# A change to a kernel

A Trainium2 kernel in raw Bass. Each change is traced through the code before it is run; then its result is given, and at the end why.

## The reference

~~~python
import numpy as np
import jax
import jax.numpy as jnp
def _softmax(x, axis=-1):
    return jax.nn.softmax(x, axis=axis)
def _gelu(x):
    return jax.nn.gelu(x, approximate=True)
def _silu(x):
    return jax.nn.silu(x)
def _sigmoid(x):
    return jax.nn.sigmoid(x)
def _layernorm(x, axis=-1, eps=1e-05):
    m = jnp.mean(x, axis=axis, keepdims=True)
    v = jnp.var(x, axis=axis, keepdims=True)
    return (x - m) / jnp.sqrt(v + eps)
def _scatter_add(tgt, idx, src, axis=0):
    return tgt.at[idx].add(src)
def _segment_sum(src, seg, n):
    return jax.ops.segment_sum(src, seg, n)
kernel_name = 'mk_seq_preln_d1_jaxref_r4_c6da50'
def setup_inputs(seed: int=0):
    np.random.seed(seed)
    _w = jnp.asarray
    def _L0_attn_setup():
        import jax, jax.numpy as jnp
        import numpy as np
        B, T, D = (4, 1024, 256)
        HD = 64
        H = D // HD
        C = 64
        key = jax.random.key(seed)
        k1, k2, k3 = jax.random.split(key, 3)
        out = jax.random.normal(k1, (B, T, D), jnp.float32)
        W_write = jax.random.normal(k2, (D, D), jnp.float32) * 0.03
        W_read = jax.random.normal(k3, (D, D), jnp.float32) * 0.03
        decay = jnp.full((H,), 4.6, jnp.float32)
        log_alpha = jnp.log(jnp.full((H,), 0.03, jnp.float32))
        return {'out': out, 'W_write': W_write, 'W_read': W_read, 'decay': decay, 'log_alpha': log_alpha}
    _L0_attn_in = _L0_attn_setup()
    def _L0_ffn_setup():
        import jax, jax.numpy as jnp
        import numpy as np
        NUM_EXPERTS = 8
        TOP_K = 2
        key = jax.random.key(seed)
        ks = jax.random.split(key, 6)
        B, S, D, F = (2, 512, 256, 1024)
        E = NUM_EXPERTS
        sd = 1.0 / np.sqrt(D)
        sf = 1.0 / np.sqrt(F)
        return {'x': jax.random.normal(ks[0], (B, S, D), dtype=jnp.float32), 'gate_w': jax.random.normal(ks[1], (E, D), dtype=jnp.float32) * sd, 'w1': jax.random.uniform(ks[2], (F, E, D), dtype=jnp.float32, minval=-sd, maxval=sd), 'b1': jax.random.uniform(ks[3], (E, F), dtype=jnp.float32, minval=-sd, maxval=sd), 'w2': jax.random.uniform(ks[4], (D, E, F), dtype=jnp.float32, minval=-sf, maxval=sf), 'b2': jax.random.uniform(ks[5], (E, D), dtype=jnp.float32, minval=-sf, maxval=sf)}
    _L0_ffn_in = _L0_ffn_setup()
    _d = {'L0_attn_out': _L0_attn_in['out'], 'L0_attn_W_write': _L0_attn_in['W_write'], 'L0_attn_W_read': _L0_attn_in['W_read'], 'L0_attn_decay': _L0_attn_in['decay'], 'L0_attn_log_alpha': _L0_attn_in['log_alpha'], 'L0_ffn_gate_w': _L0_ffn_in['gate_w'], 'L0_ffn_w1': _L0_ffn_in['w1'], 'L0_ffn_b1': _L0_ffn_in['b1'], 'L0_ffn_w2': _L0_ffn_in['w2'], 'L0_ffn_b2': _L0_ffn_in['b2']}
    _x0 = _d['L0_attn_out']
    _d['L0_attn_out'] = jax.random.normal(jax.random.fold_in(jax.random.key(seed), 1), (2, 2048, 256), dtype=_x0.dtype)
    del _x0
    return _d
def reference(L0_attn_out, L0_attn_W_write, L0_attn_W_read, L0_attn_decay, L0_attn_log_alpha, L0_ffn_gate_w, L0_ffn_w1, L0_ffn_b1, L0_ffn_w2, L0_ffn_b2):
    def _L0_attn_ref(out, W_write, W_read, decay, log_alpha):
        import jax, jax.numpy as jnp
        import numpy as np
        B, T, D = (4, 1024, 256)
        HD = 64
        H = D // HD
        C = 64
        Bb, Tt, Dd = out.shape
        d, Hh, Cc = (HD, D // HD, C)
        out32 = out.astype(jnp.float32)
        gamma = jax.nn.sigmoid(decay)
        log_gamma = jnp.log(gamma)
        v = (out32 @ W_write.T).reshape(Bb, Tt, Hh, d).transpose(0, 2, 1, 3)
        rk = out32.reshape(Bb, Tt, Hh, d).transpose(0, 2, 1, 3)
        wk = jnp.pad(rk[:, :, :-1], ((0, 0), (0, 0), (1, 0), (0, 0)))
        BH = Bb * Hh
        gamma_bh = jnp.tile(gamma, Bb)
        log_gamma_bh = jnp.tile(log_gamma, Bb)
        nC = Tt // Cc
        v_ch = v.reshape(BH, nC, Cc, d).transpose(1, 0, 2, 3)
        rk_ch = rk.reshape(BH, nC, Cc, d).transpose(1, 0, 2, 3)
        wk_ch = wk.reshape(BH, nC, Cc, d).transpose(1, 0, 2, 3)
        p = jnp.arange(Cc)
        diffs = jnp.clip(p[:, None] - 1 - p[None, :], 0)
        causal = p[:, None] > p[None, :]
        M = jnp.exp(diffs[None].astype(jnp.float32) * log_gamma_bh[:, None, None]) * causal[None]
        g_p = gamma_bh[:, None] ** p[None, :].astype(jnp.float32)
        g_w = gamma_bh[:, None] ** (Cc - 1 - p)[None, :].astype(jnp.float32)
        g_C = gamma_bh ** Cc
        def scan_fn(W, chunk):
            rk_c, wk_c, v_c = chunk
            inter = jnp.einsum('bij,bcj->bci', W, rk_c) * g_p[:, :, None]
            S = jnp.einsum('bcd,bkd->bck', rk_c, wk_c)
            intra = jnp.einsum('bck,bkd->bcd', S * M, v_c)
            W_new = g_C[:, None, None] * W + jnp.einsum('bci,bcj->bij', v_c * g_w[:, :, None], wk_c)
            return (W_new, inter + intra)
        W0 = jnp.zeros((BH, d, d), jnp.float32)
        _, reads = jax.lax.scan(scan_fn, W0, (rk_ch, wk_ch, v_ch))
        reads = reads.transpose(1, 0, 2, 3).reshape(Bb, Hh, Tt, d)
        alpha = jnp.exp(log_alpha)[None, :, None, None]
        reads = (alpha * reads).transpose(0, 2, 1, 3).reshape(Bb, Tt, Dd)
        return out + (reads @ W_read.T).astype(out.dtype)
    def _L0_ffn_ref(x, gate_w, w1, b1, w2, b2):
        import jax, jax.numpy as jnp
        import numpy as np
        NUM_EXPERTS = 8
        TOP_K = 2
        logits = jnp.einsum('bsd,ed->bse', x, gate_w)
        probs = jax.nn.softmax(logits, axis=-1)
        topk_probs, topk_idx = jax.lax.top_k(probs, TOP_K)
        oh = jax.nn.one_hot(topk_idx, NUM_EXPERTS, dtype=x.dtype)
        h = jnp.einsum('bsd,fed,bske->bskf', x, w1, oh)
        h = h + jnp.take(b1, topk_idx, axis=0)
        h = jax.nn.gelu(h)
        y = jnp.einsum('bskf,def,bske->bskd', h, w2, oh)
        y = y + jnp.take(b2, topk_idx, axis=0)
        out = jnp.sum(y * topk_probs[..., None], axis=-2)
        return out
    x = L0_attn_out
    x = x + _L0_attn_ref(_layernorm(x, axis=-1), L0_attn_W_write, L0_attn_W_read, L0_attn_decay, L0_attn_log_alpha)
    x = x + _L0_ffn_ref(_layernorm(x, axis=-1), L0_ffn_gate_w, L0_ffn_w1, L0_ffn_b1, L0_ffn_w2, L0_ffn_b2)
    return x
_drawn_inputs = setup_inputs
def setup_inputs(seed=0):
    import zlib
    import numpy as np
    out = dict(_drawn_inputs(seed))
    spreads = {'L0_attn_decay': (4.599999904632568, 0.2), 'L0_attn_log_alpha': (-3.5065579414367676, 0.2)}
    factors = {'L0_ffn_b1': 8.0, 'L0_ffn_b2': 8.0}
    for name, (base, spread) in spreads.items():
        noise = np.random.default_rng([zlib.crc32(name.encode()), seed]).standard_normal(out[name].shape)
        drawn = base * np.exp(spread * noise) if base else spread * noise
        out[name] = jnp.asarray(drawn.astype(out[name].dtype))
    for name, factor in factors.items():
        out[name] = (out[name] * factor).astype(out[name].dtype)
    return out
~~~

## The kernel

This version passes the check below. Parts that the changes do not touch are left out, as marked.

~~~python
from contextlib import ExitStack
import numpy as np
import concourse.bass as bass
from concourse import mybir
F32 = mybir.dt.float32
F16 = mybir.dt.float16
BF16 = mybir.dt.bfloat16
I32 = mybir.dt.int32
U32 = mybir.dt.uint32
ALU = mybir.AluOpType
ACT = mybir.ActivationFunctionType
AX = mybir.AxisListType
P = 128
B, T, D = 2, 2048, 256
H, HD = 4, 64
E, F = 8, 1024
KD = D // P
MF = F // P
NCH = T // P
TOK = B * T
EPS = 1e-5
TILE = 256
SQ = 32
NQ = P // SQ
CAP = TILE + TOK
HALF = TILE // 2
NW = -(-(2 * TOK - E * (TILE - 1)) // TILE)
NN = (2 * TOK - NW * TILE + E * (HALF - 1)) // HALF
NT = NW + NN
ROW = D + E + 1
WSCALE = 64.0
PIECE = 1024
NPIECE = E * 4
EW = 4 * 2 * PIECE
HIGH_LOW = ((0, 0), (0, 1), (1, 0))
LAG = 5
ROWS = 4
NE = 4
NF = NW - NE
WIDE = [i < NE or i % 2 == 0 for i in range(NT)]
assert NF == NN and sum(WIDE) == NW
GROUP = [sum(4 if w else 2 for w in WIDE[:i]) for i in range(NT + 1)]
UNIT = [sum(2 if w else 1 for w in WIDE[:i]) for i in range(NT + 1)]
NG = GROUP[NT]
GROUP_TILE = [i for i in range(NT) for _ in range(GROUP[i], GROUP[i + 1])]
STARTS = {GROUP[i]: i for i in range(2, NT)}
UNIT_TILE = [i for i in range(NT) for _ in range(UNIT[i], UNIT[i + 1])]
CONST = {}
# ... lines 49 to 54 left out
NCONST = _at
# ... lines 56 to 78 left out
def build(nc, x, w_write, w_read, decay, log_alpha, gate_w, experts, b1, b2, const, out):
    with ExitStack() as ctx:
        def sb(name, shape, dt=F32):
            return ctx.enter_context(nc.sbuf_tensor(name, shape, dt))
        def sem(name):
            return ctx.enter_context(nc.semaphore(name))
        sent = nc.dram_tensor("sent_rows", (E * CAP, ROW), F32, kind="Internal").ap()
# ... lines 86 to 89 left out
        def const_of(name, rows=P):
            a, w = CONST[name]
            return consts[0:rows, a:a + w]
        ident = const_of("ident")
        before = const_of("before")
        ident16 = sb("ident16", [P, P], F16)
        before16 = sb("before16", [P, P], BF16)
        ones16 = sb("ones16", [P, P], BF16)
        proj16 = sb("proj16", [P, 2, 2, KD * D], F16)
        wwT16 = proj16[:, :, 0].rearrange("p h (k d) -> p h k d", k=KD)
        wrT16 = proj16[:, :, 1].rearrange("p h (k d) -> p h k d", k=KD)
        gateT = sb("gateT", [P, KD, E])
        gam = sb("gam", [P, H])
        lng = sb("lng", [P, H + KD])
        alphas = sb("alphas", [P, H + KD])
        decayM = sb("decayM", [P, 2, KD, P])
        decayQ = sb("decayQ", [P, KD, P])
        decayK = sb("decayK", [P, H])
        decayC = sb("decayC", [P, KD])
        b1T = sb("b1T", [P, E, MF])
        minus_half = sb("minus_half", [P, 1])
        warm = sb("warm", [P, 1])
        zcol = sb("zcol", [P, B * KD, 1])
        base = sb("base", [P, E])
        token_i = sb("token_i", [P, 2 * NCH], I32)
        pad = sb("pad", [P, 2, ROW])
        tab = sb("tab", [P, 4 * E + 9 * NF])
        cmp, cmp2, cmp3 = (sb(n, [P, E * TOK // HALF]) for n in ("cmp", "cmp2", "cmp3"))
        tab_i = sb("tab_i", [P, 2 * NT], I32)
        tile_row_i = tab_i[:, 0:NT]
        tile_exp_i = tab_i[:, NT:2 * NT]
        tile_in = sb("tile_in", [P, 8, E + 1])
        b1_cur = sb("b1_cur", [P, 2, MF])
        gate_cur = sb("gate_cur", [P, 8])
        tileT = sb("tileT", [P, KD * TILE])
        ARENA = 13144
        arena = sb("arena", [P, ARENA])
        at = [0]
# ... lines 128 to 138 left out
        scores = carve(2 * H * P).rearrange("p (b s k t) -> p b s k t", b=2, s=2, k=KD)
        state = carve(B * KD * HD).rearrange("p (b k i) -> p b k i", b=2, k=KD)
        end_early = at[0]
        res = carve(4 * 2 * D)
# ... lines 143 to 149 left out
        at[0] = 0
# ... lines 151 to 187 left out
        psum = ctx.enter_context(nc.psum_tensor("psum", [P, 8, 512], F32))
# ... lines 189 to 196 left out
        ps_state = psum[:, 6, 0:B * KD * HD].rearrange("p (b k i) -> p b k i", b=2, k=KD)
# ... lines 198 to 204 left out
        setup_act = sem("setup_act")
        setup_dve = sem("setup_dve")
# ... lines 207 to 212 left out
        S = {n: sem(n) for n in (
# ... lines 214 to 232 left out
        def active(n, lag):
            return 0 <= n - lag < NCH
        def reached(eng, name, n):
            if n >= 0:
                eng.wait_ge(S[name], n + 1)
# ... lines 238 to 243 left out
        def stage_one(step):
            for n in range(NCH + 2):
                step(n)
# ... lines 247 to 250 left out
        def res_of(n):
            a = (n % 4) * (B * D)
            return res[:, a:a + B * D].rearrange("p (b d) -> p b d", b=B)
        def both(rows, n):
            return rows[0:B * T, :].rearrange("(b t) d -> t b d", b=B)[n * P:(n + 1) * P]
        def splits(n):
            return [2 * n, 2 * n + 1] if n < NCH else []
        def has(i):
            return 0 <= i < NT
# ... lines 260 to 274 left out
        def _(sp):
# ... lines 276 to 294 left out
            def step(n):
                par = n % 2
                if active(n + 1, 0) and n > 0:
                    load_x(n + 1, 1 - par)
                for j in splits(n + 1):
                    load_piece(j)
                if n in (4, 5):
                    sp.wait_ge(setup_dve, 18)
                    for e in range((n - 4) * E // 2, (n - 3) * E // 2):
                        sp.dma_start(sent[e * CAP:e * CAP + TILE, :].rearrange("(p c) w -> p (c w)", c=2),
                                     pad[:].rearrange("p c w -> p (c w)")).then_inc(pad_out, 16)
                    if n == 5:
                        sp.wait_ge(setup_pool, 3)
                        sp.dma_start(out[TOK:TOK + TILE, :].rearrange("(p c) d -> p (c d)", c=2),
                                     zrow).then_inc(zrow_out, 16)
                if n == NCH + 1:
                    sp.wait_ge(early_done, 1)
                    for m in range(NCH - LAG - ROWS, NCH - LAG):
                        scattered(sp, m)
                    for name in ("res_done", "xn_done", "keys_done", "xT_ps"):
                        reached(sp, name, NCH - 1)
                    load_rows(0)
                    load_rows(1)
                if active(n, 3):
                    m = n - 3
                    reached(sp, "x1_done", m)
                    if active(n, 1):
                        reached(sp, "res_done", m + 2)
                    sp.dma_start(both(out, m), res_of(m)).then_inc(x1_out[1 - par], 16)
# ... lines 324 to 355 left out
        def _(pool):
# ... lines 357 to 365 left out
            def step(n):
                par = n % 2
                if active(n, 5):
                    m = n - 5
                    if m == 0:
                        pool.wait_ge(setup_dve, 18)
                    scattered(pool, m - ROWS)
                    pool.tensor_copy(row[:, m % ROWS, :, ROW - 1].bitcast(I32),
                                     token_i[:, 2 * m:2 * m + 2]).then_inc(S["token_done"], 1)
                for lag, moments, ve, rs, shift, got, mid, end, last, used, ago in (
                        (0, moments1, ve1, rs1[par], shift1[par], "moments1_done", "ve1_done", "rs1_done",
                         "shift1_done", "res_done", 1),
                        (3, moments2, ve2, rs2, shift2, "moments2_done", "ve2_done", "rs2_done", "shift2_done",
                         "xm_done", 0)):
                    if active(n, lag):
                        m = n - lag
                        reached(pool, got, m)
                        reached(pool, used, m - ago - 1)
                        pool.tensor_scalar(ve, moments[:, :, 1], EPS, None, ALU.add)
                        pool.tensor_scalar(shift, moments[:, :, 0], -1.0, None, ALU.mult).then_inc(S[mid], 1)
                        reached(pool, mid, m)
                        pool.tensor_tensor(rs, ve, minus_half[:].to_broadcast([P, B]), ALU.pow).then_inc(S[end], 1)
                        reached(pool, end, m)
                        pool.tensor_tensor(shift, shift, rs, ALU.mult).then_inc(S[last], 1)
                if active(n, 0):
                    pool.tensor_scalar(gain1[par], rs1[par], 1.0, None, ALU.add).then_inc(S["gain1_done"], 1)
                if active(n, 5):
                    m = n - 5
                    for name in ("token_done", "xm_done", "gates_done", "slot_i_done"):
                        reached(pool, name, m)
                    for b in range(B):
                        for k in range(2):
                            at_bk = slot_i[:, m % ROWS, 2 * b + k:2 * b + k + 1]
                            pool.indirect_dma_start(
                                out=sent, out_offset=bass.IndirectOffsetOnAxis(ap=at_bk, axis=0),
                                in_=row[:, m % ROWS, b, :], in_offset=None).then_inc(row_out[m % ROWS], 16)
# ... lines 402 to 423 left out
        def _(a):
            a.wait_ge(decay_in, 32)
            a.activation(gam[:], gam[:], ACT.Exp, scale=-1.0).then_inc(setup_act, 1)
            a.wait_ge(setup_dve, 2)
            a.activation(lng[:, 0:H], gam[:], ACT.Ln).then_inc(setup_act, 1)
            a.wait_ge(setup_act, 2)
            a.wait_ge(const_in, 16)
            for h in range(H):
                a.activation(decayM[:, h % 2, h // 2, :], const_of("gap"), ACT.Exp, scale=lng[:, h:h + 1],
                             bias=alphas[:, h:h + 1])
            a.activation(decayK[:], lng[:, 0:H], ACT.Exp, scale=const_of("left")).then_inc(setup_act, 1)
            a.wait_ge(setup_dve, 6)
            for k in range(KD):
                a.activation(decayQ[:, k, :], const_of("index"), ACT.Exp, scale=lng[:, H + k:H + k + 1],
                             bias=alphas[:, H + k:H + k + 1]).then_inc(setup_act, 1)
            a.activation(decayC[:], lng[:, H:H + KD], ACT.Exp, scale=float(P)).then_inc(setup_act, 1)
            a.wait_ge(setup_act, 6)
            def split_high(j):
                a.wait_ge(w_in[j % 4], 16 * (j // 4 + 1))
                reached(a, "wlo_done", j - 1)
                a.activation(halves[:, j * 2 * PIECE:j * 2 * PIECE + PIECE], weights[:, (j + 1) * PIECE:(j + 2) * PIECE],
                             ACT.Copy, scale=WSCALE).then_inc(S["whi_done"], 1)
            def normed_transposed(m):
                reached(a, "mT_ps", m)
                reached(a, "logit_ps", m - 1)
                a.activation(xmT.rearrange("p b k t -> p (b k t)"), ps_mT.rearrange("p b k t -> p (b k t)"),
                             ACT.Copy).then_inc(S["mT_done"], 1)
            def high_tile(i):
                came(a, "turned_done", i)
                came(a, "h_ps", GROUP[max(i - 1, 0)] - 1)
                n = rows_of(i)
                a.activation(turned[:, i % 2, 0, :, 0:n].rearrange("p k (g t) -> p k g t", t=SQ),
                             tileT[:, 0:KD * n].rearrange("p (g k t) -> p k g t", k=KD, t=SQ),
                             ACT.Copy).then_inc(S2["thi_done"], 1)
            def exponential(m):
                reached(a, "shifted_done", m)
                a.activation(shifted, shifted, ACT.Exp).then_inc(S["exp_done"], 1)
            def normalise(m):
                reached(a, "shift2_done", m)
                if m < 2:
                    a.wait_ge(setup_dve, 14)
                scattered(a, m - ROWS)
                for b in range(B):
                    last = a.activation(row[:, m % ROWS, b, 0:D], res_of(m)[:, b], ACT.Identity, scale=rs2[:, b:b + 1],
                                        bias=shift2[:, b:b + 1])
                last.then_inc(S["xm_done"], 1)
            def chunk_keys(m):
                s = m % 2
                reached(a, "xn_done", m)
                reached(a, "state_ps", m - 2)
                for h in range(H):
                    d = slice(h * HD, (h + 1) * HD)
                    last = a.activation(keys[:, s, :, d], xn[:, s, :, d], ACT.Copy,
                                        scale=decayK[:, h:h + 1])
                last.then_inc(S["keys_done"], 1)
            def chunk_values(m):
                reached(a, "val_ps", m)
                reached(a, "state_ps", m - 1)
                reached(a, "read_ps", m - 1)
                a.activation(vals, ps_val, ACT.Copy, scale=1.0 / WSCALE).then_inc(S["val_done"], 1)
            def chunk_normalise(m):
                s = m % 2
                reached(a, "shift1_done", m)
                reached(a, "xT_ps", m - 2)
                for b in range(B):
                    last = a.activation(xn[:, s, b], xt[:, s, b], ACT.Identity, scale=rs1[s][:, b:b + 1],
                                        bias=shift1[s][:, b:b + 1])
                last.then_inc(S["xn_done"], 1)
            def reads_high(m):
                s = m % 2
                reached(a, "read_ps", m)
                reached(a, "proj_ps", m - 1)
                reached(a, "readlo_done", m - 1)
                a.activation(readsT[:, 0, s, :, :, 1:P + 1].rearrange("p b k t -> p (b k) t"),
                             ps_read.rearrange("p b k t -> p (b k) t"), ACT.Copy)
                a.activation(readsT[:, 0, 1 - s, :, :, 0:1].rearrange("p b k t -> p (b k) t"),
                             ps_read[:, :, :, P - 1:P].rearrange("p b k t -> p (b k) t"),
                             ACT.Copy).then_inc(S["read_done"], 1)
            def chunk_high(m):
                s = m % 2
                reached(a, "xT_ps", m)
                reached(a, "score_ps", m - 2)
                reached(a, "val_ps", m - 2)
                a.activation(xnT[:, 0, s, :, :, 0:P].rearrange("p b k t -> p (b k) t"),
                             ps_xT.rearrange("p b k t -> p (b k) t"), ACT.Copy).then_inc(S["xT_done"], 1)
            def last_column(m):
                if m < NCH:
                    reached(a, "xT_ps", m)
                reached(a, "read_ps", m - 3)
                s = (m - 1) % 2
                for k in range(KD):
                    src = zcol[:, 0:B] if m == NCH else ps_xT[:, :, k, 0:1]
                    a.activation(queries[:, s, :, k, P - 1:P], src, ACT.Copy, scale=decayQ[:, k, P - 1:P])
                src = zcol[:] if m == NCH else ps_xT[:, :, :, 0:1].rearrange("p b k t -> p (b k) t")
                a.activation(xnT[:, 0, s, :, :, P:P + 1].rearrange("p b k t -> p (b k) t"), src,
                             ACT.Copy).then_inc(S["xcol_done"], 1)
            def chunk_residual(m):
                s = m % 2
                reached(a, "gain1_done", m)
                loaded(a, x1_out[s], m - 4, s)
                for b in range(B):
                    last = a.activation(res_of(m)[:, b], xt[:, s, b], ACT.Identity, scale=gain1[s][:, b:b + 1],
                                        bias=shift1[s][:, b:b + 1])
                last.then_inc(S["res_done"], 1)
            def step(n):
                if n == 1:
                    a.wait_ge(proj_in, 32)
                    a.activation(proj16[:, 0].rearrange("p w c -> p (w c)"), proj_words.rearrange("p w c -> p (w c)"),
                                 ACT.Copy, scale=WSCALE).then_inc(setup_act, 1)
                if 1 < n <= NCH + 1:
                    last_column(n - 1)
                if active(n, 1):
                    chunk_high(n - 1)
                for j in splits(n)[0:1]:
                    split_high(j)
                if active(n, 1):
                    chunk_residual(n - 1)
                if active(n, 5):
                    exponential(n - 5)
                if active(n, 4):
                    normed_transposed(n - 4)
                if active(n, 2):
                    chunk_values(n - 2)
                for j in splits(n)[1:2]:
                    split_high(j)
                if active(n, 1):
                    chunk_keys(n - 1)
                if active(n, 0):
                    chunk_normalise(n)
                if n == NCH + 1:
                    high_tile(0)
                if active(n, 2):
                    reads_high(n - 2)
                if active(n, 3):
                    normalise(n - 3)
            stage_one(step)
            def gelu(g):
                i = GROUP_TILE[g]
                came(a, "h_ps", g)
                if g == GROUP[i]:
                    came(a, "prep_done", i)
                if g == 0:
                    for name in ("read_ps", "state_ps"):
                        reached(a, name, NCH - 1)
                came(a, "split_done", g - 2)
# ... lines 569 to 575 left out
            def scale(i):
                for u in units(i):
                    came(a, "ybias_done", u)
                    a.activation(yout[:, u % 4], yout[:, u % 4], ACT.Copy,
                                 scale=gate_cur[:, u % 8:u % 8 + 1]).then_inc(S2["yout_done"], 1)
            normed_transposed(NCH - 2)
            exponential(NCH - 3)
            exponential(NCH - 2)
# ... lines 584 to 586 left out
            high_tile(1)
            normed_transposed(NCH - 1)
            gelu(2)
            exponential(NCH - 1)
# ... lines 591 to 599 left out
        def _(v):
            v.wait_ge(setup_act, 1)
            v.tensor_scalar(gam[:], gam[:], 1.0, None, ALU.add).then_inc(setup_dve, 1)
            v.wait_ge(setup_dve, 1)
            v.reciprocal(gam[:], gam[:]).then_inc(setup_dve, 1)
            for got, table in ((1, alphas), (2, lng)):
                v.wait_ge(setup_act, got)
                for side in range(2):
                    rows = slice(side * HD, (side + 1) * HD)
                    v.tensor_copy(table[rows, H:H + KD],
                                  table[rows, 0:H].rearrange("p (k s) -> p k s", s=2)[:, :, side]).then_inc(setup_dve, 1)
            v.memset(ones16[:], 1.0).then_inc(setup_dve, 1)
            v.wait_ge(const_in, 16)
            v.tensor_copy(base[:], const_of("region")).then_inc(setup_dve, 1)
            v.tensor_copy(token_i[:], const_of("token")).then_inc(setup_dve, 1)
            v.tensor_copy(ident16[:], ident).then_inc(setup_dve, 1)
            v.tensor_copy(before16[:], before).then_inc(setup_dve, 1)
            v.wait_ge(setup_pool, 4)
            for c in range(2):
                a0 = CONST["padtoken"][0] + c
                v.tensor_copy(pad[:, c, ROW - 1:ROW].bitcast(I32), consts[:, a0:a0 + 1]).then_inc(setup_dve, 1)
            v.wait_ge(setup_dve, 13)
            def split_low(j):
                reached(v, "whi_done", j)
                v.scalar_tensor_tensor(out=halves[:, j * 2 * PIECE + PIECE:(j + 1) * 2 * PIECE],
                                       in0=weights[:, (j + 1) * PIECE:(j + 2) * PIECE], scalar=WSCALE,
                                       in1=halves[:, j * 2 * PIECE:j * 2 * PIECE + PIECE], op0=ALU.mult,
                                       op1=ALU.subtract).then_inc(S["wlo_done"], 1)
            def moments(n):
                reached(v, "stats1_done", n)
                reached(v, "ve1_done", n - 1)
                for b in range(B):
                    last = v.bn_aggr(moments1[:, b], stats1[:, b])
                last.then_inc(S["moments1_done"], 1)
            def largest(m):
# ... lines 635 to 643 left out
                last.then_inc(S["top_at_done"], 1)
            def choose(m):
                reached(v, "top_at_done", m)
                v.tensor_tensor(pick[:], const_of("experts").unsqueeze(1).unsqueeze(1).to_broadcast([P, B, 2, E]),
                                top_at[:, :, 0:2].unsqueeze(3).to_broadcast([P, B, 2, E]),
                                ALU.is_equal).then_inc(S["pick_done"], 1)
                reached(v, "pick_done", m)
                reached(v, "rank_ps", m - 1)
                v.tensor_tensor(mask[:], pick[:, :, 0], pick[:, :, 1], ALU.add).then_inc(S["mask_done"], 1)
            def weigh_gates(m):
                reached(v, "exp_done", m)
                v.tensor_reduce(esum, shifted, AX.X, ALU.add).then_inc(S["esum_done"], 1)
                reached(v, "mask_done", m)
                v.tensor_tensor(masked, shifted, mask[:], ALU.mult).then_inc(S["masked_done"], 1)
            def place(m):
                reached(v, "rank_ps", m)
                reached(v, "base_done", m - 1)
                v.tensor_tensor(slots, ps_rank, base[:].unsqueeze(1).to_broadcast([P, B, E]),
                                ALU.add).then_inc(S["slots_done"], 1)
                reached(v, "esum_done", m)
                v.reciprocal(rsum, esum).then_inc(S["rsum_done"], 1)
                reached(v, "slots_done", m)
                v.tensor_tensor(base[:], ps_total, base[:], ALU.add).then_inc(S["base_done"], 1)
                v.tensor_tensor(picked[:], pick[:], slots.unsqueeze(2).to_broadcast([P, B, 2, E]),
                                ALU.mult).then_inc(S["picked_done"], 1)
                reached(v, "rsum_done", m)
                reached(v, "masked_done", m)
                scattered(v, m - ROWS)
                v.tensor_tensor(row[:, m % ROWS, :, D:D + E], masked, rsum.unsqueeze(2).to_broadcast([P, B, E]),
                                ALU.mult).then_inc(S["gates_done"], 1)
                reached(v, "picked_done", m)
                with nc.allow_low_precision(reason="whole numbers below 2**24"):
                    v.tensor_reduce(slot_i[:, m % ROWS], picked[:].rearrange("p b k e -> p (b k) e"), AX.X,
                                    ALU.add).then_inc(S["slot_i_done"], 1)
            def residual(m):
                reached(v, "proj_ps", m)
                reached(v, "res_done", m)
                v.scalar_tensor_tensor(out=res_of(m), in0=ps_proj, scalar=1.0 / WSCALE, in1=res_of(m),
                                       op0=ALU.mult, op1=ALU.add).then_inc(S["x1_done"], 1)
            def residual_stats(m):
                reached(v, "moments2_done", m - 1)
                reached(v, "x1_done", m)
                for b in range(B):
                    last = v.bn_stats(stats2[:, b], res_of(m)[:, b])
                last.then_inc(S["stats2_done"], 1)
            def residual_moments(m):
                reached(v, "stats2_done", m)
                reached(v, "ve2_done", m - 1)
                for b in range(B):
                    last = v.bn_aggr(moments2[:, b], stats2[:, b])
                last.then_inc(S["moments2_done"], 1)
            def logits(m):
                reached(v, "logit_ps", m)
                reached(v, "top_at_done", m - 1)
                v.tensor_copy(logit, ps_logit).then_inc(S["logit_done"], 1)
            def chunk_stats(m):
                s = m % 2
                reached(v, "moments1_done", m - 1)
                loaded(v, x_in[s], m, s)
                for b in range(B):
                    last = v.bn_stats(stats1[:, b], xt[:, s, b])
                last.then_inc(S["stats1_done"], 1)
            def carry(m):
                if m == 0:
                    v.wait_ge(setup_act, 6)
                reached(v, "state_ps", m)
                reached(v, "read_ps", m)
                reached(v, "state_done", m - 1)
                for k in range(KD):
                    last = v.scalar_tensor_tensor(out=state[:, :, k], in0=state[:, :, k], scalar=decayC[:, k:k + 1],
                                                  in1=ps_state[:, :, k], op0=ALU.mult, op1=ALU.add)
                last.then_inc(S["state_done"], 1)
            def chunk_low(m):
                s = m % 2
                reached(v, "xT_done", m)
                reached(v, "xcol_done", m - 1)
                last = v.tensor_tensor(xnT[:, 1, s, :, :, 0:P].rearrange("p b k t -> p (b k) t"),
                                       ps_xT.rearrange("p b k t -> p (b k) t"),
                                       xnT[:, 0, s, :, :, 0:P].rearrange("p b k t -> p (b k) t"),
                                       ALU.subtract)
                if m > 0:
                    last = v.tensor_tensor(xnT[:, 1, 1 - s, :, :, P:P + 1].rearrange("p b k t -> p (b k) t"),
                                           ps_xT[:, :, :, 0:1].rearrange("p b k t -> p (b k) t"),
                                           xnT[:, 0, 1 - s, :, :, P:P + 1].rearrange("p b k t -> p (b k) t"),
                                           ALU.subtract)
                last.then_inc(S["xlo_done"], 1)
            def weigh_scores(m):
                if m == 0:
                    v.wait_ge(setup_act, 7)
                    v.scalar_tensor_tensor(out=proj16[:, 1].rearrange("p w c -> p (w c)"),
                                           in0=proj_words.rearrange("p w c -> p (w c)"), scalar=WSCALE,
                                           in1=proj16[:, 0].rearrange("p w c -> p (w c)"), op0=ALU.mult,
                                           op1=ALU.subtract).then_inc(setup_dve, 1)
                    for side in range(2):
                        for k in range(KD):
                            v.tensor_tensor(decayM[:, side, k, :], decayM[:, side, k, :], before,
                                            ALU.mult).then_inc(setup_dve, 1)
                    v.wait_ge(setup_dve, 18)
                reached(v, "score_ps", m)
                reached(v, "read_ps", m - 1)
                for b in range(B):
                    last = v.tensor_tensor(scores[:, b].rearrange("p s k t -> p s (k t)"), ps_score[:, :, b],
                                           decayM[:].rearrange("p s k t -> p s (k t)"), ALU.mult)
                last.then_inc(S["score_done"], 1)
            def chunk_queries(m):
                s = m % 2
                if m == 0:
                    v.wait_ge(setup_act, 6)
                reached(v, "read_ps", m - 2)
                for b in range(B):
                    last = v.tensor_tensor(queries[:, s, b, :, 0:P - 1], ps_xT[:, b, :, 1:P],
                                           decayQ[:, :, 0:P - 1], ALU.mult)
                last.then_inc(S["queries_done"], 1)
            def reads_low(m):
                s = m % 2
                reached(v, "read_done", m)
                for to, frm, slot in ((slice(1, P + 1), slice(0, P), s), (slice(0, 1), slice(P - 1, P), 1 - s)):
                    last = v.tensor_tensor(readsT[:, 1, slot, :, :, to].rearrange("p b k t -> p (b k) t"),
                                           ps_read[:, :, :, frm].rearrange("p b k t -> p (b k) t"),
                                           readsT[:, 0, slot, :, :, to].rearrange("p b k t -> p (b k) t"),
                                           ALU.subtract)
                last.then_inc(S["readlo_done"], 1)
            def step(n):
                if n == NCH:
                    early()
                if active(n, 0):
                    chunk_stats(n)
                if active(n, 5):
                    largest(n - 5)
                if active(n, 1):
                    chunk_low(n - 1)
                if n == NCH + 1:
                    reached(v, "xcol_done", NCH - 1)
                    v.tensor_copy(xnT[:, 1, (NCH - 1) % 2, :, :, P:P + 1].rearrange("p b k t -> p (b k) t"),
                                  zcol[:]).then_inc(S["xlo_done"], 1)
                if active(n, 3):
                    carry(n - 3)
                if active(n, 0):
                    moments(n)
                for j in splits(n)[0:1]:
                    split_low(j)
                if active(n, 3):
                    residual(n - 3)
                if active(n, 2):
                    weigh_scores(n - 2)
                if active(n, 3):
                    residual_stats(n - 3)
                if active(n, 5):
                    choose(n - 5)
                if active(n, 3):
                    residual_moments(n - 3)
                if n == NCH + 1:
                    turn(0)
                for j in splits(n)[1:2]:
                    split_low(j)
                if active(n, 5):
                    weigh_gates(n - 5)
                if active(n, 1):
                    chunk_queries(n - 1)
                if active(n, 5):
                    place(n - 5)
                if n == NCH + 1:
                    low_tile(0)
                if active(n, 2):
                    reads_low(n - 2)
                if active(n, 4):
                    logits(n - 4)
            count = [0]
            def link(ins):
                count[0] += 1
                ins.then_inc(table_step, 1)
                v.wait_ge(table_step, count[0])
            tiles, ends, firsts, spare = (tab[:, i * E:(i + 1) * E] for i in range(4))
            t_shift, t_exp, t_begin, t_off, t_end, t_first, t_own, t_base, t_start = (
                tab[:, 4 * E + i * NF:4 * E + (i + 1) * NF] for i in range(9))
            def count_tiles(rows, steps, n):
                c3 = cmp[:, 0:E * n].rearrange("p (e j) -> p e j", e=E)
                link(v.tensor_tensor(c3, rows.unsqueeze(2).to_broadcast([P, E, n]),
                                     const_of(steps).unsqueeze(1).to_broadcast([P, E, n]), ALU.is_gt))
                link(v.tensor_reduce(tiles, c3, AX.X, ALU.add))
                c4 = cmp[:, 0:E * E].rearrange("p (e j) -> p e j", e=E)
                link(v.tensor_tensor(c4, tiles.unsqueeze(1).to_broadcast([P, E, E]),
                                     const_of("upto").rearrange("p (e j) -> p e j", e=E), ALU.mult))
                link(v.tensor_reduce(ends, c4, AX.X, ALU.add))
            def early():
# ... lines 829 to 839 left out
                c6 = cmp2[:, 0:NE * E].rearrange("p (t e) -> p t e", t=NE)
                link(v.tensor_tensor(c6, c5, spread, ALU.mult))
                v.tensor_scalar(t_base[:, t], t_exp[:, t], float(CAP), float(TILE), ALU.mult, ALU.add)
                v.tensor_scalar(spare, spare, float(NE), None, ALU.min)
                link(v.tensor_reduce(t_begin[:, t], c6, AX.X, ALU.max))
# ... lines 845 to 847 left out
                link(v.scalar_tensor_tensor(out=t_start[:, t], in0=t_off[:, t], scalar=float(TILE), in1=t_base[:, t],
                                            op0=ALU.mult, op1=ALU.add))
                v.scalar_tensor_tensor(out=firsts, in0=firsts, scalar=float(TILE), in1=const_of("region"),
                                       op0=ALU.mult, op1=ALU.add)
# ... lines 852 to 927 left out
            def turn(i):
                v.wait_ge(rows_ld[i % 2], 16 * NQ * (i // 2 + 1))
                came(v, "tlo_done", i - 1)
                w = slice(0, KD * rows_of(i))
                v.transpose(tileT[:, w], tile_rows[:, i % 2, w]).then_inc(S2["turned_done"], 1)
            def low_tile(i):
                came(v, "thi_done", i)
                n = rows_of(i)
                view = lambda part: turned[:, i % 2, part, :, 0:n].rearrange("p k (g t) -> p k g t", t=SQ)
                v.tensor_tensor(view(1), tileT[:, 0:KD * n].rearrange("p (g k t) -> p k g t", k=KD, t=SQ), view(0),
                                ALU.subtract).then_inc(S2["tlo_done"], 1)
# ... lines 939 to 1007 left out
        def _(pe):
# ... lines 1009 to 1029 left out
            def score_experts(m):
                reached(pe, "mT_done", m)
                if m == 0:
                    pe.wait_ge(gate_in, 32)
                for b in range(B):
                    for k in range(KD):
                        last = pe.matmul(ps_logit[:, b], xmT[:, b, k], gateT[:, k], start=(k == 0),
                                         stop=(k == KD - 1))
                last.then_inc(S["logit_ps"], 1)
            def rank(m):
                reached(pe, "mask_done", m)
                if m == 0:
                    pe.wait_ge(setup_dve, 18)
                reached(pe, "x1_done", min(m + 2, NCH - 1))
                if m > NCH - LAG:
                    reached(pe, "base_done", m - 1)
                pe.matmul(ps_rank, before16[:], mask[:], start=True, stop=True)
                pe.matmul(ps_rank[:, 1], ones16[:], mask[:, 0], start=False, stop=True, skip_group_check=True)
                pe.matmul(ps_total, ones16[:], mask[:, 0], start=True, stop=False)
                pe.matmul(ps_total, ones16[:], mask[:, 1], start=False, stop=True).then_inc(S["rank_ps"], 1)
            def turn_chunk(m):
                s = m % 2
# ... lines 1052 to 1057 left out
            def weigh(m):
                s = m % 2
                reached(pe, "xlo_done", m + 1)
                reached(pe, "score_done", m - 1)
                for b in range(B):
                    for side in range(2):
                        d = slice(side * HD, (side + 1) * HD)
                        for k in range(KD):
                            for at, (x, y) in enumerate(HIGH_LOW):
                                last = pe.matmul(ps_score[:, side, b, k * P:(k + 1) * P],
                                                 xnT[d, x, s, b, k, 0:P], xnT[d, y, s, b, k, 1:P + 1],
                                                 start=(at == 0), stop=(at == 2))
                last.then_inc(S["score_ps"], 1)
            def values(m):
                s = m % 2
                reached(pe, "xlo_done", m + 1)
                reached(pe, "val_done", m - 1)
                if m == 0:
                    pe.wait_ge(setup_dve, 14)
                for b in range(B):
                    for at, (k, x, w) in enumerate(three):
                        last = pe.matmul(ps_val[:, b], xnT[:, x, s, b, k, 1:P + 1], wwT16[:, w, k],
                                         start=(at == 0), stop=(at == len(three) - 1))
                last.then_inc(S["val_ps"], 1)
            def reads(m):
                s = m % 2
                reached(pe, "val_done", m)
                reached(pe, "state_done", m - 1)
                reached(pe, "queries_done", m)
                if m == 0:
                    pe.wait_ge(setup_pool, 2)
                reached(pe, "score_done", m)
                reached(pe, "readlo_done", m - 1)
                for b in range(B):
                    for k in range(KD):
                        for side in range(2):
                            h = 2 * k + side
                            pe.matmul(ps_read[side * HD:(side + 1) * HD, b, k], vals[:, b, h * HD:(h + 1) * HD],
                                      scores[:, b, side, k], start=(b == 0 and k == 0), stop=True,
                                      skip_group_check=True)
                for b in range(B):
                    for k in range(KD):
                        for side in range(2):
                            d = slice(side * HD, (side + 1) * HD)
                            last = pe.matmul(ps_read[d, b, k], state[d, b, k], queries[d, s, b, k],
                                             start=False, stop=True, skip_group_check=True)
                last.then_inc(S["read_ps"], 1)
            def states(m):
                s = m % 2
                reached(pe, "keys_done", m)
                for b in range(B):
                    for h in range(H):
                        d, cols = slice(h % 2 * HD, (h % 2 + 1) * HD), slice(h * HD, (h + 1) * HD)
                        last = pe.matmul(ps_state[d, b, h // 2], keys[:, s, b, cols], vals[:, b, cols],
                                         start=True, stop=True)
                last.then_inc(S["state_ps"], 1)
            def step(n):
                if active(n, 1):
                    turn_chunk(n - 1)
                if active(n, 3):
                    project(n - 3)
                if active(n, 4):
                    turn_normed(n - 4)
                if active(n, 2):
                    weigh(n - 2)
                if active(n, 2):
                    values(n - 2)
                if active(n, 4):
                    score_experts(n - 4)
                if active(n, 2):
                    reads(n - 2)
                if active(n, 5):
                    rank(n - 5)
                if active(n, 2):
                    states(n - 2)
            stage_one(step)
            def w1_of(e, k, lo, m):
                return halves[:, bass.ds(e * EW + ((2 * k + lo) * PIECE + m * P), P)]
            def w2_of(e, m):
                both_halves = halves[:, bass.ds(e * EW + (2 * (2 + m // 4) * PIECE + m % 4 * D), 2 * PIECE)]
                return both_halves.rearrange("p (l c) -> p l c", l=2)[:, :, 0:D]
            e_of = {}
            def load_experts(i):
                k = min(NE, NT - i)
                _, got = nc.values_load_multi_w_load_instructions(
                    tile_exp_i[0:1, i:i + k], engines=(mybir.EngineType.PE,), min_val=0, max_val=E - 1,
                    skip_runtime_bounds_check_because="the table holds a minimum with the last expert")
                for n, e in enumerate(got):
                    e_of[i + n] = e
            def pair(f, z):
# ... lines 1148 to 1162 left out
                for r in range(4):
                    if f is not None:
                        for mm, k in [(r // 2, r % 2)] if WIDE[i] else [(r, 0), (r, 1)]:
                            for at, (lo, part) in enumerate(((0, 0), (0, 1), (1, 0))):
                                last = pe.matmul(ps_h[:, f % 2, mm * n:(mm + 1) * n],
                                                 w1_of(e_of[i], k, lo, per * (f - GROUP[i]) + mm),
                                                 turned[:, i % 2, part, k, 0:n],
                                                 start=(k == 0 and at == 0), stop=(k == KD - 1 and at == 2))
                        if r == 3:
                            last.then_inc(S2["h_ps"], 1)
# ... lines 1173 to 1207 left out
def kernel(L0_attn_out, L0_attn_W_write, L0_attn_W_read, L0_attn_decay, L0_attn_log_alpha,
# ... lines 1209 to 1229 left out
    args = [nc.dram_tensor(f"in_{n}", v.shape, mybir.dt.from_np(v.dtype), kind="ExternalInput").ap()
            for n, v in arrays.items()]
    out = nc.dram_tensor("out", (TOK + TILE, D), F32, kind="ExternalOutput").ap()
# ... lines 1233 to 1236 left out
~~~

## The check

Each version is built for the chip and then run in the instruction-level simulator with its race detector on. The run must end, and the outputs must be finite and agree with the reference within bounds. A version can fail by a data race, a semaphore race, a deadlock, NaN or inf, wrong values, a read of memory that it has not written, or a refusal by the build. The simulator fills memory that was never written with NaN and refuses most reads of bytes that still belong to an earlier tile.

## Change 1, to the kernel above

~~~diff
--- before.py
+++ after.py
@@ -106,6 +106,7 @@
         decayQ = sb("decayQ", [P, KD, P])
         decayK = sb("decayK", [P, H])
         decayC = sb("decayC", [P, KD])
+        fade = sb("fade", [P, KD, P])
         b1T = sb("b1T", [P, E, MF])
         minus_half = sb("minus_half", [P, 1])
         warm = sb("warm", [P, 1])
@@ -467,6 +468,9 @@
                     last = a.activation(row[:, m % ROWS, b, 0:D], res_of(m)[:, b], ACT.Identity, scale=rs2[:, b:b + 1],
                                         bias=shift2[:, b:b + 1])
                 last.then_inc(S["xm_done"], 1)
+            def carry(m):
+                reached(a, "state_ps", m)
+                a.activation(state, ps_state, ACT.Copy).then_inc(S["state_done"], 1)
             def chunk_keys(m):
                 s = m % 2
                 reached(a, "xn_done", m)
@@ -530,26 +534,28 @@
                     a.wait_ge(proj_in, 32)
                     a.activation(proj16[:, 0].rearrange("p w c -> p (w c)"), proj_words.rearrange("p w c -> p (w c)"),
                                  ACT.Copy, scale=WSCALE).then_inc(setup_act, 1)
+                if active(n, 3):
+                    carry(n - 3)
                 if 1 < n <= NCH + 1:
                     last_column(n - 1)
                 if active(n, 1):
                     chunk_high(n - 1)
+                if active(n, 1):
+                    chunk_residual(n - 1)
                 for j in splits(n)[0:1]:
                     split_high(j)
+                if active(n, 4):
+                    normed_transposed(n - 4)
                 if active(n, 1):
-                    chunk_residual(n - 1)
+                    chunk_keys(n - 1)
+                if active(n, 2):
+                    chunk_values(n - 2)
                 if active(n, 5):
                     exponential(n - 5)
-                if active(n, 4):
-                    normed_transposed(n - 4)
-                if active(n, 2):
-                    chunk_values(n - 2)
+                if active(n, 0):
+                    chunk_normalise(n)
                 for j in splits(n)[1:2]:
                     split_high(j)
-                if active(n, 1):
-                    chunk_keys(n - 1)
-                if active(n, 0):
-                    chunk_normalise(n)
                 if n == NCH + 1:
                     high_tile(0)
                 if active(n, 2):
@@ -703,16 +709,6 @@
                 for b in range(B):
                     last = v.bn_stats(stats1[:, b], xt[:, s, b])
                 last.then_inc(S["stats1_done"], 1)
-            def carry(m):
-                if m == 0:
-                    v.wait_ge(setup_act, 6)
-                reached(v, "state_ps", m)
-                reached(v, "read_ps", m)
-                reached(v, "state_done", m - 1)
-                for k in range(KD):
-                    last = v.scalar_tensor_tensor(out=state[:, :, k], in0=state[:, :, k], scalar=decayC[:, k:k + 1],
-                                                  in1=ps_state[:, :, k], op0=ALU.mult, op1=ALU.add)
-                last.then_inc(S["state_done"], 1)
             def chunk_low(m):
                 s = m % 2
                 reached(v, "xT_done", m)
@@ -738,7 +734,9 @@
                         for k in range(KD):
                             v.tensor_tensor(decayM[:, side, k, :], decayM[:, side, k, :], before,
                                             ALU.mult).then_inc(setup_dve, 1)
-                    v.wait_ge(setup_dve, 18)
+                    for k in range(KD):
+                        v.tensor_scalar(fade[:, k], ident, decayC[:, k:k + 1], None, ALU.mult).then_inc(setup_dve, 1)
+                    v.wait_ge(setup_dve, 20)
                 reached(v, "score_ps", m)
                 reached(v, "read_ps", m - 1)
                 for b in range(B):
@@ -777,37 +775,35 @@
                     v.tensor_copy(xnT[:, 1, (NCH - 1) % 2, :, :, P:P + 1].rearrange("p b k t -> p (b k) t"),
                                   zcol[:]).then_inc(S["xlo_done"], 1)
                 if active(n, 3):
-                    carry(n - 3)
+                    residual(n - 3)
                 if active(n, 0):
                     moments(n)
+                if active(n, 5):
+                    choose(n - 5)
+                if active(n, 3):
+                    residual_stats(n - 3)
+                if active(n, 2):
+                    weigh_scores(n - 2)
                 for j in splits(n)[0:1]:
                     split_low(j)
-                if active(n, 3):
-                    residual(n - 3)
-                if active(n, 2):
-                    weigh_scores(n - 2)
-                if active(n, 3):
-                    residual_stats(n - 3)
-                if active(n, 5):
-                    choose(n - 5)
                 if active(n, 3):
                     residual_moments(n - 3)
                 if n == NCH + 1:
                     turn(0)
-                for j in splits(n)[1:2]:
-                    split_low(j)
                 if active(n, 5):
                     weigh_gates(n - 5)
                 if active(n, 1):
                     chunk_queries(n - 1)
+                if active(n, 4):
+                    logits(n - 4)
                 if active(n, 5):
                     place(n - 5)
+                for j in splits(n)[1:2]:
+                    split_low(j)
                 if n == NCH + 1:
                     low_tile(0)
                 if active(n, 2):
                     reads_low(n - 2)
-                if active(n, 4):
-                    logits(n - 4)
             count = [0]
             def link(ins):
                 count[0] += 1
@@ -1105,11 +1101,18 @@
             def states(m):
                 s = m % 2
                 reached(pe, "keys_done", m)
+                if m == 1:
+                    pe.wait_ge(setup_dve, 20)
                 for b in range(B):
                     for h in range(H):
                         d, cols = slice(h % 2 * HD, (h % 2 + 1) * HD), slice(h * HD, (h + 1) * HD)
                         last = pe.matmul(ps_state[d, b, h // 2], keys[:, s, b, cols], vals[:, b, cols],
-                                         start=True, stop=True)
+                                         start=(b == 0 and h < 2), stop=True, skip_group_check=True)
+                if m > 0:
+                    for b in range(B):
+                        for k in range(KD):
+                            last = pe.matmul(ps_state[:, b, k], fade[:, k], state[:, b, k], start=False, stop=True,
+                                             skip_group_check=True)
                 last.then_inc(S["state_ps"], 1)
             def step(n):
                 if active(n, 1):
@@ -1122,12 +1125,12 @@
                     weigh(n - 2)
                 if active(n, 2):
                     values(n - 2)
+                if active(n, 5):
+                    rank(n - 5)
                 if active(n, 4):
                     score_experts(n - 4)
                 if active(n, 2):
                     reads(n - 2)
-                if active(n, 5):
-                    rank(n - 5)
                 if active(n, 2):
                     states(n - 2)
             stage_one(step)
~~~

### Trace

1. Hunks in order.
 - `fade = sb("fade", [P, KD, P])`: new fp32 SBUF tensor, 2*128*4 = 1024 bytes per partition.
 - New ACT `carry(m)`: reads `ps_state` (bank 6, columns 0:256), writes `state`, increments `state_done`.
 - ACT `step`: `carry(n-3)` comes first; `chunk_residual`, `normed_transposed`, `chunk_keys`, `chunk_normalise` go earlier, `exponential` later.
 - DVE `carry` is removed, with its waits on `setup_act` 6, `state_ps`, `read_ps`, `state_done`.
 - DVE `weigh_scores(0)`: two writes of `fade`; `setup_dve` ends at 20.
 - DVE `step`: `residual`, `choose`, `residual_stats`, `logits` earlier; both `split_low` later.
 - PE `states`: wait for `setup_dve` 20 at m == 1, new start flags, four added matmuls `fade[:, k]` x `state`.
 - PE `step`: `rank` goes ahead of `score_experts` and `reads`.

2. `setup_dve` count. Add 1, reciprocal 2, the `alphas` copies 3-4, the `lng` copies 5-6, `ones16` 7, `base` 8, `token_i` 9, `ident16` 10, `before16` 11, `pad` 13. In `weigh_scores(0)`: `proj16` low 14, four `decayM` products 18, two `fade` 20. The waits for 14 and 18 elsewhere keep their meaning, since all these increments come from one strict-FIFO engine. PE's wait for 20 matches the last one.

3. Is `decayC` ready for `fade`? ACT increments `setup_act`: exp 1, ln 2, `decayK` 3, `decayQ` 4-5, `decayC` 6, `proj16` 7. `weigh_scores(0)` opens with `v.wait_ge(setup_act, 7)`. `ident` is covered by DVE's earlier wait on `const_in`. The op takes an fp32 tensor and a [P,1] scalar, both from partition 0, which is legal. `chunk_queries(0)` has its own wait for `setup_act` 6, so the removed one leaves no gap.

4. Mathematics. `fade[:, k]` is diagonal with `decayC[p, k]`, so `fade.T @ state[:, b, k]` is [128,64] and equals the old `state * decayC`. `ps_state` then holds the complete new state and ACT copies it. At m == 0 the old state is zero and the fade matmuls are omitted, which agrees. At m == 1 `state` holds the copy of chunk 0, and so on through m = 15. `decayC` enters once per chunk, as before.

5. Do the flags accumulate properly? `start=(b == 0 and h < 2)`: h = 0 writes partitions 0:64 and clears bank 6's bits over quadrants 0-1; h = 1 does so for quadrants 2-3. By the Trainium skill's PSUM page, the clear covers the whole 2 KiB bank in the quadrants written, and a matmul without the flag overwrites where the bit is clear. So h = 2, 3 and all of b = 1, on disjoint (b, k) columns, overwrite. h = 1 shares h = 0's columns but in other quadrants. After the eight products every (b, k) column has its bit in all four quadrants, so the fade matmuls add. No other PE instruction is issued inside the chain. Stale values from the prior chunk cannot enter.

6. `state` and `ps_state` hazards. `reads(m)` waits `state_done` for m-1 before reading `state`; `states(m)` follows it on PE, so it also reads `state` after that copy, and overwrites bank 6 only after `carry(m-1)` has read it. ACT `carry(m)` overwrites `state` after `state_ps` m. Does that cover `reads(m)`? The TensorE page states that MATMULs start and complete in program order, and `state_ps` is on the last matmul of `states(m)`, after all of `reads(m)`. For m = 0, `reads(0)` waits `setup_pool` 2 ahead of the initial read, and `carry(0)` comes after it. Ordered.

7. Bank 6 now has ACT as reader in place of DVE. Could another small PSUM view live there and be read by DVE at the same time? The lines placing `ps_rank`, `ps_total`, `ps_logit` are left out. In the earlier version `states` came directly after `rank` while `place` read rank's output, and `logits` could read while `states` wrote; neither pair was ordered by a printed line. A version that passes therefore cannot plausibly have those views in bank 6. This is an inference, kept as residual risk.

8. `rank` ahead of `reads`: does it lose the `score_done(n-2)` ordering? Its printed waits are `mask_done` m and `x1_done` min(m+2, 15), i.e. `residual(n-3)`. That wait fits `ps_rank` overlaying `ps_proj`; if it lay in a score bank, the wait would have been redundant after `reads`. `x1_done` is still explicit. The next `project` is left out; DVE still issues `place(n-5)` before `reads_low(n-2)`. `place(m-1)` precedes `choose(m)` on DVE, so `mask_done` m still covers the reads of `ps_total`.

9. `logits` moved ahead of `place`. It waits `logit_ps` and `top_at_done` m-1, and `largest(n-5)` is still earlier in the step. `weigh_gates` already consumed `shifted`. Reading `ps_logit` sooner only shortens its life.

10. Deadlock, middle trip n = 8. ACT `carry(5)` waits `states(5)` from PE step 7. That needs `score_done` 5 (DVE step 7), `val_done` 5 and `keys_done` 5 (ACT steps 7 and 6), `mask_done` 2 and `x1_done` 4 for `rank(2)` (DVE step 7). None needs ACT step 8. Then `split_high(16)` waits `wlo_done` 15, at the end of DVE step 7: behind `logits(3)` and `place(2)`, fed by PE step 7, and `exponential(2)` of ACT step 7. `split_high(17)` waits `wlo_done` 16, after `weigh_scores(6)`; `weigh(6)` needs `xlo_done` 7 from DVE's `chunk_low(7)`, which waits for `chunk_high(7)`, already issued by ACT. `chunk_values(6)` needs only `values(6)`. `chunk_normalise(8)` needs Pool after `moments(8)`, after `residual(5)`. No cycle.

11. First and last trips. At n = 3 `carry(0)` runs and `states(1)` waits for 20, given by DVE in step 2. At n = 17 `carry(14)` waits PE step 16; `last_column(16)` follows it, then DVE's extra `xlo_done`, then `weigh(15)`. `carry(15)` is not called, as before. `gelu(0)` waits both `read_ps` and `state_ps` 15, which also covers the later last read of `state`. Other arena overlays are left out.

12. Waits removed from DVE: `weigh_scores` keeps `read_ps` m-1 and `chunk_queries` keeps `read_ps` m-2. DVE no longer touches `state`. The 1 KiB of growth: printed tensors plus the raw weights come to roughly 205 KB against about 212,800 bytes; the exact total depends on hidden lines, but room appears to remain.

13. Weighing. No printed line shows a fault. The riskiest new access is ACT's overwrite of `state` while PE reads it twice per chunk; `reached(a, "state_ps", m)` with `reached(pe, "state_done", m - 1)` closes it. Remaining risk lies in the hidden bank layout. The version is expected to pass.

Verdict before the run: it passes the check (chance of passing: 80 in 100).

### Result

The version passed the check.

## Why change 1 passed

A near version gave wrong values:

~~~text
output 0 (2, 2048, 256): relative error 1.414e-01 (under 2e-2 is asked for); farthest at (0, 264, 154): -4.406595230102539 for -1.5915457010269165
~~~

From that version to this one:

~~~diff
--- before.py
+++ after.py
@@ -1108,5 +1108,5 @@
                         d, cols = slice(h % 2 * HD, (h % 2 + 1) * HD), slice(h * HD, (h + 1) * HD)
                         last = pe.matmul(ps_state[d, b, h // 2], keys[:, s, b, cols], vals[:, b, cols],
-                                         start=True, stop=(m == 0), skip_group_check=True)
+                                         start=(b == 0 and h < 2), stop=True, skip_group_check=True)
                 if m > 0:
                     for b in range(B):
~~~

The riskiest place is the recurrent state, now summed in one PSUM bank: eight key-value products, then four `fade` matmuls with `start=False`. The PSUM skill page decides it: on trn2 a starting matmul clears the written-bits, not the data, of its whole 2 KiB bank in the quadrants it writes, and a non-starting matmul adds only where the bit is set. `ps_state` lies entirely in bank 6.

`start=(b == 0 and h < 2)` clears each half of the partitions once, before any product there. The later products use other columns, find clear bits, overwrite and set them, so every `fade` matmul adds.

The near version had `start=True` on all eight. In each partition half the last start, b = 1 with h = 2 or 3, left bits only on the columns of b = 1, k = 1. The other three (b, k) blocks were overwritten by the decayed old state, and the chunk's own product was lost. The first `fade` matmuls run in `states(1)`, and `reads(2)` is the first reader of that result, so errors begin at token 257: `queries` and `readsT` are shifted by one token, so `reads(2)` serves tokens 257 to 384, and token 256 comes from the last column of `reads(1)`. The message's farthest point, batch 0, token 264, is in chunk 2 and in a lost batch. The change of `stop` decides nothing: by the same page `last_mm` behaves as no flag. A run on a chip: not run.

The trace in hindsight. Step 5 decided it: the starts in each partition half come first, the remaining products overwrite on clear bits, and the `fade` matmuls add. Step 6 correctly orders the overwrite of `state` after both PE reads.

Step 10 is false in "`chunk_values(6)` needs only `values(6)`": it also waits for `state_ps` 5 and `read_ps` 5. The conclusion stands, because `carry(5)`, earlier on ACT, already waits for `state_ps` 5, which follows `reads(5)` on PE.

Step 8 leaves out two of the printed waits of `rank`: `setup_dve` 18 at m == 0, and `base_done` m - 1 when m > 11. Its ordering argument does not suffer.

Steps 7 and 8 inferred the bank layout, and step 12 estimated the space, from left-out lines. The pass shows that the build found room and the simulator met no conflict on the paths it ran; it does not show the layout.

To carry over. When a decay or carry term moves into PSUM accumulation, list every start flag in that bank and quadrant in issue order, and check that no start comes after a product to which a later non-starting matmul must add.
